# A change to a kernel

A Trainium2 kernel in raw Bass. Each change is traced through the code before it is run; then its result is given, and at the end why.

## The inputs

The reference program's inputs, by name, type and shape:

~~~text
x: float32 [8, 64, 512]
ctx_1024: float32 [8, 1601, 512]
mask_SxS2_ik0: int32 [64, 1601]
L0_xattn_Wq: float32 [512, 512]
L0_xattn_Wk: float32 [512, 512]
L0_xattn_Wv: float32 [512, 512]
L0_xattn_gru_wih: float32 [1536, 512]
L0_xattn_gru_whh: float32 [1536, 512]
L0_xattn_gru_bih: float32 [1536]
L0_xattn_gru_bhh: float32 [1536]
L0_xattn_slot_norm_w: float32 [512]
L0_xattn_input_norm_w: float32 [512]
L0_attn_ln_w: float32 [512]
L0_attn_ln_b: float32 [512]
L0_attn_A_log: float32 [512, 16]
L0_attn_B_mat: float32 [512, 16]
L0_attn_C_mat: float32 [512, 16]
L0_attn_D_vec: float32 [512]
L0_attn_out_w: float32 [512, 512]
L0_attn_out_b: float32 [512]
L0_attn_ln2_w: float32 [512]
L0_attn_ln2_b: float32 [512]
L0_attn_ffn1_w: float32 [2048, 512]
L0_attn_ffn1_b: float32 [2048]
L0_attn_ffn2_w: float32 [512, 2048]
L0_attn_ffn2_b: float32 [512]
L0_ffn_conv_w: float32 [512, 512, 3]
L0_ffn_conv_b: float32 [512]
L0_ffn_wqkv: float32 [1536, 512]
L0_ffn_bqkv: float32 [1536]
L0_ffn_wo: float32 [512, 512]
L0_ffn_bo: float32 [512]
L0_ffn_ln1_g: float32 [512]
L0_ffn_ln1_b: float32 [512]
L0_ffn_gate_w: float32 [512, 8]
L0_ffn_gate_b: float32 [8]
L0_ffn_w1: float32 [8, 512, 2048]
L0_ffn_b1: float32 [8, 2048]
L0_ffn_w2: float32 [8, 2048, 512]
L0_ffn_b2: float32 [8, 512]
L0_ffn_ln2_g: float32 [512]
L0_ffn_ln2_b: float32 [512]
L1_xattn_Wq: float32 [512, 512]
L1_xattn_bq: float32 [512]
L1_xattn_Wk: float32 [512, 512]
L1_xattn_bk: float32 [512]
L1_xattn_Wv: float32 [512, 512]
L1_xattn_bv: float32 [512]
L1_xattn_Wo: float32 [512, 512]
L1_xattn_bo: float32 [512]
L1_attn_Wq: float32 [512, 512]
L1_attn_bq: float32 [512]
L1_attn_Wk: float32 [512, 512]
L1_attn_bk: float32 [512]
L1_attn_Wv: float32 [512, 512]
L1_attn_bv: float32 [512]
L1_attn_Wo: float32 [512, 512]
L1_attn_bo: float32 [512]
L1_ffn_router_w: float32 [512, 8]
L1_ffn_w1: float32 [8, 512, 2048]
L1_ffn_w2: float32 [8, 2048, 512]
~~~

## The kernel

This version passes the check below. Parts that the changes do not touch are left out, as marked.

~~~python
import numpy as np
import concourse.bass as bass
from concourse import mybir
from contextlib import ExitStack, contextmanager
FP32, BF16, I32 = mybir.dt.float32, mybir.dt.bfloat16, mybir.dt.int32
FP32R = mybir.dt.float32r
ALU, ACT, AX = mybir.AluOpType, mybir.ActivationFunctionType, mybir.AxisListType
B, S, D = 8, 64, 512
T = B * S
P = 128
KC = D // P
M = 1601
MT = -(-M // P)
MP = MT * P
MLAST = M - (MT - 1) * P
HALF = [(0, 6), (6, MT - 6)]
H, HD = 16, 32
# ... lines 18 to 20 left out
CAP = T // E_
N_STATE = 16
RING = 4
MB = MP // 4
NEG = -1e30
AHEAD = 100
S1_TILES = ["wq", "wk", "wv"] + [f"{w}{g}" for g in (0, 2, 1) for w in ("whh", "wih")]
SMALL = [f"s1.{n}" for n in S1_TILES]
SMALL += ["s2.out"] + [f"s2.{w}{j}" for j in range(FS) for w in ("ffn1_", "ffn2_")]
SMALL += [f"s3.conv{k}" for k in range(3)] + ["s3.wq", "s3.wk", "s3.wv", "s3.wo"]
SMALL += ["s4.wq", "s4.wk", "s4.wv", "s4.wo", "s5.wq", "s5.wk", "s5.wv", "s5.wo"]
AT = {n: i for i, n in enumerate(SMALL)}
# ... lines 33 to 39 stand in the diff
    _n += _w
NVEC = _n
ROWS = [("gate_b", 8), ("bv3", D), ("bv4", D), ("bv5", D), ("iota_slot", D), ("iota_e", 4 * E_), ("in_last", 1)]
RAT, _n = {}, 0
for _k, _w in ROWS:
    RAT[_k] = _n
    _n += _w
NROW = _n
# ... lines 48 to 50 left out
        self.at, self.per = {}, {}
# ... lines 52 to 60 left out
    def step(self, name=None, by=1):
        return self.load(self.own_key, name, by)
    def same(self, name, other=None):
        self.new.at[name] = self.new.at[other] if other else (self.own_key, self.count[self.own_key], self.inside)
    def done(self, name, back=0):
        key, n, loop = self.marks.at.get(name, (self.own_key, 1, None))
        per, reps = self.marks.per.get((loop, key), (0, 1))
        if loop is None:
            return self.sems[key], n
        if loop == self.inside:
            assert n - per * back >= 0, (name, n, per)
            return self.sems[key], n - per * back + self.i * per
        return self.sems[key], n + per * (reps - 1)
# ... lines 74 to 81 left out
        self.new.at[name] = (key, self.count[key], loop)
    def own(self):
        n = self.count.get(self.own_key, 0)
        if self.inside is not None:
            n = n + self.i * self.marks.per.get((self.inside, self.own_key), (0, 1))[0]
        return self.sems[self.own_key], n
    @contextmanager
    def loop(self, eng, name, reps):
        before = dict(self.count)
# ... lines 91 to 104 left out
def build(nc, marks, new, t, stages=(1, 2, 3, 4, 5, 6)):
    ctx = ExitStack()
    with ctx:
        address = {}
        def sb(name, shape, dt=FP32):
            address[name] = nc.sbuf_base
            return ctx.enter_context(nc.sbuf_tensor(name, shape, dt))
        def part(name, of, k=0, n=D):
            return nc.alloc_sbuf_tensor_at(name, [P, KC, n], FP32R, offset=address[of] + round(4 * k * KC * D))
        X = sb("X", [P, KC, T])
        TS = [sb(f"T{k}", [P, KC, T]) for k in range(6)]
        ring = [sb(f"ring{s}", [P, KC, D]) for s in range(RING)]
        RA, RB, RC = (sb(n, [P, MT * D]) for n in ("RA", "RB", "RC"))
        n0 = HALF[0][1]
# ... lines 119 to 129 left out
        rows = sb("rows", [P, NROW])
# ... lines 131 to 135 left out
        rstd = sb("rstd", [P, T])
# ... lines 137 to 141 left out
        maskneg = sb("maskneg", [P, MP], BF16)
# ... lines 143 to 148 left out
        CL = [part("C_low0", "RA", 0, n0 * P), part("C_low1", "RA", n0 * P / D, HALF[1][1] * P)]
        CH = [part("C_high0", "T4", 0, n0 * P), part("C_high1", "T0", 0, HALF[1][1] * P)]
# ... lines 151 to 160 left out
        PS = ctx.enter_context(nc.psum_tensor("PS", [P, 8, 512], FP32))
        def v(name, c=0):
            k = VAT[name] + c
            return vec[:, k:k + 1]
# ... lines 165 to 167 left out
        block = ctx.enter_context(nc.Block())
        def bank(k, n=512):
            return PS[:, k, 0:n]
# ... lines 171 to 189 left out
        slot, before, place = {}, {}, 0
        last = [None] * RING
        for name, tile in order:
            if tile is None:
                place = -(-place // RING) * RING
# ... lines 195 to 230 left out
        def linear_pe(pe, at, tag, terms, banks, outs, after=(), chunks=None):
# ... lines 232 to 275 left out
        def by_group(a):
# ... lines 277 to 283 left out
        def norm_mean(pe, at, tag, x, after, k0=0):
# ... lines 285 to 294 left out
        def norm_scale(pe, at, tag, k0=0):
# ... lines 296 to 301 left out
        def norm_root(act, at, tag, eps):
            act.wait_ge(*at.done(f"{tag}.var"))
            act.activation(RSTD, PS[:, 6, P:2 * P], ACT.Sqrt, bias=v(eps)).then_inc(*at.step(f"{tag}.root"))
        def norm_act(act, at, tag, eps, xc):
            act.activation(unread[:, :], C["ident"][:, 0:1], ACT.Sqrt).then_inc(*at.step())
            for c in range(KC):
                act.wait_ge(*at.done(f"{tag}.centred.{c}"))
                act.activation(TS[5][:, c, :], xc[:, c, :], ACT.Square).then_inc(*at.step(f"{tag}.square.{c}"))
            norm_root(act, at, tag, eps)
        def norm_centre(dve, at, tag, x, xc, k0=0):
# ... lines 312 to 314 left out
            for c in range(KC):
                dve.tensor_tensor(by_group(xc[:, c, :]), by_group(x[:, c, :]), spread(k0), ALU.subtract).then_inc(*at.step(f"{tag}.centred.{c}"))
# ... lines 317 to 319 left out
        def norm_apply(dve, at, tag, xc, y, w=None, b=None, k0=0):
            dve.wait_ge(*at.done(f"{tag}.scale"))
# ... lines 322 to 332 left out
        def norm_dve(dve, at, tag, x, y, w=None, b=None, xc=None, k0=0):
# ... lines 334 to 367 left out
        def s1_pool(pool, at):
# ... lines 369 to 392 left out
            pool.wait_ge(*at.done("s1.wk"))
# ... lines 394 to 399 left out
            for it in range(3):
                L, N = f"s1.{it}", f"s1.{it + 1}"
# ... lines 402 to 441 left out
        def s1_pe(pe, at):
# ... lines 443 to 458 left out
            def product(oc):
                if oc == 0:
                    pe.wait_ge(*at.done("s1.wq"))
                    pe.wait_ge(*at.done("s1.wk"))
# ... lines 463 to 478 left out
            for it in range(3):
# ... lines 480 to 496 left out
                def transposes(b, h):
# ... lines 498 to 507 left out
                    mm.then_inc(*at.step(f"{L}.T{h}.{b}"))
# ... lines 509 to 530 left out
                def turn(b):
# ... lines 532 to 554 left out
                def recurrent(k, between=None):
                    w, tag, banks, first, last = GRU[k]
                    xh, xl, ready = (SLH, SLL, "state") if w[:3] == "whh" else (SNH, SNL, "update")
                    pe.wait_ge(*at.done(f"{L}.{w}.low"))
                    for oc in range(KC):
# ... lines 560 to 565 left out
                        for c in range(KC):
                            if oc == 0 and tag == "r":
                                pe.wait_ge(*at.done(f"{L}.{ready}.low{c}"))
# ... lines 569 to 618 left out
        def s1_act(act, at):
            def product_out(oc):
                act.wait_ge(*at.done(f"s1.G.{oc}"))
                act.activation(wt("s1.0.G")[:, oc, :], bank(PBANK[oc]), ACT.Copy, scale=v("slot_w", oc)).then_inc(*at.step(f"s1.G.{oc}.out"))
            def merged_out(j, kcs):
                g = GATES[j]
                for kc in kcs:
# ... lines 626 to 630 left out
                    act.activation(SPARE[j][kc], bank(MBANK[j][kc]).rearrange("p (c k) -> p c k", c=KC), ACT.Copy,
                                   scale=v("in_w", kc)).then_inc(*at.step(f"s1.m{g}.{kc}.out"))
# ... lines 633 to 635 left out
            def q_out(L, oc):
                act.wait_ge(*at.done(f"{L}.q.{oc}"))
                act.activation(SN[:, oc, :], bank(oc), ACT.Copy, scale=inws[:, oc:oc + 1]).then_inc(*at.step(f"{L}.q.{oc}.out"))
            def squares(b, h):
# ... lines 640 to 643 left out
                for m in range(m0, m0 + mt):
                    act.activation(unused[m % 2], cn(0, m), ACT.Square, accum_out=ssq[:, 0, m:m + 1]).then_inc(*at.step(f"s1.0.ssq.{b}"))
# ... lines 646 to 659 left out
            for it in range(3):
# ... lines 661 to 672 left out
                act.activation(rstd[:, :], bank(6), ACT.Sqrt, bias=v("eps6")).then_inc(*at.step(f"{L}.rms.root"))
                for oc in (1, 2, 3):
                    q_out(L, oc)
                def scores_out(b, h):
                    m0, mt = HALF[h]
                    act.wait_ge(*at.done(f"{L}.S{h}.{b}"))
                    if b:
                        act.wait_ge(*at.done(f"{L}.T{h}.{b - 1}"))
                    if h == 0:
                        act.activation(ss[:, 0:n0 * P].rearrange("p (a m) -> p a m", a=2),
                                       PS[:, 0:2, 0:n0 * S], ACT.Copy).then_inc(*at.step(f"{L}.S{h}.{b}.out"))
# ... lines 684 to 697 left out
                def high(k):
# ... lines 699 to 702 left out
                    act.activation(GH[k % 2][:, :, :], wt(w)[:, :, :], ACT.Copy).then_inc(*at.step(w + ".high"))
# ... lines 704 to 786 left out
            dve.tensor_tensor(kconv[:, :, 0:1], kconv[:, :, 0:1], vec[:, VAT["D"]:VAT["D"] + 4].unsqueeze(2), ALU.add).then_inc(*at.step("s2.response"))
            dve.wait_ge(*at.own())
        def s1_dve(dve, at):
# ... lines 790 to 794 left out
            def squares(b, h):
# ... lines 796 to 799 left out
                for m in range(m0, m0 + mt):
                    dve.wait_ge(*at.own())
                    dve.scalar_tensor_tensor(out=unused[2], in0=cn(1, m), scalar=1.0, in1=cn(1, m), op0=ALU.mult, op1=ALU.mult,
                                             accum_out=ssq[:, 1, m:m + 1]).then_inc(*at.step())
# ... lines 804 to 817 left out
            for it in range(3):
# ... lines 819 to 883 left out
                def low(k):
                    w = f"{L}.{GRU[k][0]}"
                    dve.wait_ge(*at.done(w + ".high"))
                    dve.tensor_tensor(ring_part[slot[w]][:, :, :], wt(w)[:, :, :], GH[k % 2][:, :, :].bitcast(FP32),
                                      ALU.subtract).then_inc(*at.step(w + ".low"))
# ... lines 889 to 897 left out
                for b in range(PAIRS):
# ... lines 899 to 911 left out
                    if b == PAIRS - 2:
                        if it == 0:
                            dve.wait_ge(*at.done(f"s1.m{GATES[1]}.stored"))
                        for c in range(KC):
                            dve.wait_ge(*at.done(f"{L}.state.high{c}"))
                            dve.tensor_tensor(SLL[:, c, :], SL[:, c, :], SLH[:, c, :].bitcast(FP32), ALU.subtract).then_inc(*at.step(f"{L}.state.low{c}"))
# ... lines 918 to 929 left out
                for c in range(KC):
                    dve.wait_ge(*at.done(f"{L}.update.high{c}"))
                    dve.tensor_tensor(SNL[:, c, :], UP[:, c, :], SNH[:, c, :].bitcast(FP32), ALU.subtract).then_inc(*at.step(f"{L}.update.low{c}"))
# ... lines 933 to 965 left out
        def expert_pe(pe, at, tag, w, ahead=None, between=None, turned={}):
            def hidden(s, k):
                pe.wait_ge(*at.done(w(k) + ".low"))
                for oc in range(KC):
# ... lines 970 to 973 left out
                    if (s, oc) in turned:
                        pe.wait_ge(*at.done(turned[s, oc]))
# ... lines 976 to 979 left out
            def output(s, k):
                pe.wait_ge(*at.done(w(k) + ".low"))
                for oc in range(KC):
                    if s == 0 and bank_reader.get(4 + oc):
                        pe.wait_ge(*at.done(bank_reader[4 + oc]))
                    for c in range(KC):
                        if oc == 0:
                            pe.wait_ge(*at.done(f"{tag}.h{s}.{c}.low"))
# ... lines 988 to 1002 left out
        def expert_high(act, at, w, k, ahead=None):
# ... lines 1004 to 1008 left out
            act.activation(high_at(k)[:, :, :], wt(w(k))[:, :, :], ACT.Copy).then_inc(*at.step(w(k) + ".high"))
        def expert_low(eng, at, w, k):
            eng.wait_ge(*at.done(w(k) + ".high"))
            eng.tensor_tensor(ring_part[slot[w(k)]][:, :, :], wt(w(k))[:, :, :], high_at(k)[:, :, :].bitcast(FP32),
                              ALU.subtract).then_inc(*at.step(w(k) + ".low"))
        def expert_act(act, at, tag, w, func, bias, raw, made, ahead=None, w_ahead=None, between=None):
            for k, x in enumerate(EXPERT):
# ... lines 1016 to 1028 left out
                for oc in range(KC):
                    act.wait_ge(*at.done(f"{tag}.h{s}.{oc}"))
                    if s:
                        act.wait_ge(*at.done(f"{tag}.h{s - 1}.{oc}.low"))
                    elif ahead:
                        act.wait_ge(*at.done(f"{ahead}.h3.{oc}.low"))
                    act.activation(raw[:, oc, :], bank(oc), func, bias=bias(4 * s + oc)).then_inc(*at.step())
                    act.activation(HH[s % 2][:, oc, :], bank(oc), func, bias=bias(4 * s + oc)).then_inc(*at.step(f"{tag}.h{s}.{oc}.out"))
                if between and k in between:
                    between[k]()
        def expert_dve(dve, at, tag, w, raw, made, between=None):
            for k, x in enumerate(EXPERT):
                if k + 1 < len(EXPERT) and k + 1 >= made:
                    expert_low(dve, at, w, k + 1)
                if x[0] == "a":
                    s = int(x[1])
                    for oc in range(KC):
                        dve.wait_ge(*at.done(f"{tag}.h{s}.{oc}.out"))
                        dve.tensor_tensor(HL[s % 2][:, oc, :], raw[:, oc, :], HH[s % 2][:, oc, :].bitcast(FP32),
                                          ALU.subtract).then_inc(*at.step(f"{tag}.h{s}.{oc}.low"))
                if between and k in between:
                    between[k]()
        def split_act(act, at, tag, x, ready, b):
            for c in range(KC):
                act.wait_ge(*at.done(f"{ready}.{c}"))
                act.activation(XH[:, c, :], x[:, c, :], ACT.Identity, bias=v(b, c)).then_inc(*at.step(f"{tag}.high{c}"))
        def split_dve(dve, at, tag, x, b):
            for c in range(KC):
                dve.wait_ge(*at.done(f"{tag}.high{c}"))
# ... lines 1058 to 1097 left out
        def s2_act(act, at):
# ... lines 1099 to 1102 left out
            act.activation(RSTD2, RSTD2, ACT.Sqrt, bias=v("eps5")).then_inc(*at.step("s2.ln1.root"))
            diagonals_act(act, at, range(EARLY, len(lag_groups)))
            for c in CONV_PE:
                act.wait_ge(*at.done(f"s2.lags.{c}.{S // LAGS - 1}"))
                n = pe_from[c] * S
                act.activation(Y2[:, c, n:T], bank(c)[:, n:T], ACT.Silu).then_inc(*at.step())
# ... lines 1109 to 1181 left out
        def values_of(pe, at, tag, V, bp):
            for g in range(KC):
# ... lines 1184 to 1190 left out
                mm.then_inc(*at.step(f"{tag}.T{bp}.{g}"))
# ... lines 1192 to 1194 left out
            for g in range(KC):
                pe.wait_ge(*at.done(f"{tag}.T{bp}.{g}.out"))
# ... lines 1197 to 1202 left out
        def attn_act(act, at, tag):
            def exps(bp):
                act.wait_ge(*at.done(f"{tag}.sub{bp}"))
                act.activation(raw5[bp % 2], raw5[bp % 2], ACT.Exp, scale=HD ** -0.5).then_inc(*at.step(f"{tag}.exp{bp}"))
            exps(0)
            exps(1)
            for bp in range(NBP):
                for g in range(KC):
                    act.wait_ge(*at.done(f"{tag}.T{bp}.{g}"))
                    if bp:
                        act.wait_ge(*at.done(f"{tag}.O{bp - 1}"))
                    act.activation(PT[:, g, :], bank(4 + g % 3), ACT.Copy).then_inc(*at.step(f"{tag}.T{bp}.{g}.out"))
                if bp + 2 < NBP:
                    exps(bp + 2)
        def attn_dve(dve, at, tag, O, mask, values):
            def maxima(bp):
                x, m = raw5[bp % 2], peak[bp % 2]
                ps = PS[:, 0:G, 0:KC * S].rearrange("p a (g k) -> p a g k", k=S)
                dve.wait_ge(*at.done(f"{tag}.S{bp}"))
                if bp >= 2:
                    dve.wait_ge(*at.done(f"{tag}.p{bp - 2}"))
                if mask:
                    dve.tensor_tensor(x.rearrange("p (a g) k -> p a (g k)", a=G), PS[:, 0:G, 0:KC * S],
                                      causal.rearrange("p g k -> p (g k)").unsqueeze(1).broadcast_to([P, G, KC * S]), ALU.add).then_inc(*at.step(f"{tag}.raw{bp}"))
                    dve.wait_ge(*at.own())
                    dve.tensor_reduce(m, x, AX.X, ALU.max).then_inc(*at.step())
                    dve.wait_ge(*at.own())
                    dve.tensor_tensor(x, x, m.unsqueeze(2).broadcast_to([P, H, S]), ALU.subtract).then_inc(*at.step(f"{tag}.sub{bp}"))
                    return
                dve.tensor_reduce(m.rearrange("p (a g) -> p a g", a=G), ps, AX.X, ALU.max).then_inc(*at.step())
                dve.wait_ge(*at.own())
                dve.tensor_tensor(x.rearrange("p (a g) k -> p a g k", a=G), ps,
                                  m.rearrange("p (a g) -> p a g", a=G).unsqueeze(3).broadcast_to([P, G, KC, S]), ALU.subtract).then_inc(*at.step(f"{tag}.sub{bp}"))
                at.same(f"{tag}.raw{bp}", f"{tag}.sub{bp}")
            def normalise(bp):
# ... lines 1238 to 1243 left out
                if bp >= 2:
                    dve.wait_ge(*at.done(f"{tag}.T{bp - 2}.3"))
# ... lines 1246 to 1264 left out
        def values_pe(pe, at, tag, w, x, banks, tts=range(T // P)):
# ... lines 1266 to 1277 left out
        def values_dve(dve, at, tag, V, bias, banks, tts=range(T // P)):
            for tt in tts:
                dve.wait_ge(*at.done(f"{tag}.{tt}"))
                dve.tensor_tensor(V[:, tt, :], bank(banks[tt % len(banks)]), row(bias, D), ALU.add).then_inc(*at.step(f"{tag}.{tt}.out"))
# ... lines 1282 to 1316 left out
        def gate_dve(dve, at, tag, bias, k):
            bc = lambda a: a.unsqueeze(2).broadcast_to([P, 4, E_])
            dve.wait_ge(*at.done(f"{tag}.logits"))
            dve.tensor_tensor(ga, gate_logits(k), row(bias, E_).unsqueeze(1).broadcast_to([P, 4, E_]), ALU.add).then_inc(*at.step(f"{tag}.logits.out"))
# ... lines 1321 to 1330 left out
        def high_part(act, at, w, high):
            act.wait_ge(*at.done(w))
            act.activation(high[:, :, :], wt(w)[:, :, :], ACT.Copy).then_inc(*at.step(w + ".high"))
        def low_part(eng, at, w, high):
            eng.wait_ge(*at.done(w + ".high"))
            eng.tensor_tensor(ring_part[slot[w]][:, :, :], wt(w)[:, :, :], high[:, :, :].bitcast(FP32), ALU.subtract).then_inc(*at.step(w + ".low"))
        def inner(xp, c):
            return xp[:, c, :, 1:S + 1]
        def linear3_pe(pe, at, tag, w, banks):
            pe.wait_ge(*at.done(w + ".low"))
            for oc in range(KC):
                if bank_reader.get(banks[oc]):
                    pe.wait_ge(*at.done(bank_reader[banks[oc]]))
                for c in range(KC):
                    if oc == 0:
                        pe.wait_ge(*at.done(f"s3.x3.low{c}"))
# ... lines 1347 to 1350 left out
        def s3_pool(pool, at):
# ... lines 1352 to 1366 left out
            pool.dma_start(PB, gates_out.unsqueeze(0).broadcast_to([P, E_, T])).then_inc(*at.load("gates_spread", "s3.pb"))
            for i in range(1, E_):
                expert_low(pool, at, MOE(i), 0)
        def s3_pe(pe, at):
# ... lines 1371 to 1384 left out
            pe.wait_ge(*at.done("s3.conv0.low"))
            for c in range(KC):
                pe.wait_ge(*at.done(f"s3.xp.low{c}"))
# ... lines 1388 to 1390 left out
            for k in (1, 2):
                pe.wait_ge(*at.done(f"s3.conv{k}.low"))
# ... lines 1393 to 1426 left out
        def s3_act(act, at):
# ... lines 1428 to 1430 left out
            for c in range(KC):
                act.wait_ge(*at.done(f"s3.ln.done.{c}"))
                act.activation(inner(XPH, c), TS[0][:, c, :].rearrange("p (b s) -> p b s", b=B), ACT.Copy).then_inc(*at.step(f"s3.xp.high{c}"))
            high_part(act, at, "s3.wq", W3H["s3.wq"])
            high_part(act, at, "s3.wk", W3H["s3.wk"])
            for c in range(KC):
                act.wait_ge(*at.done(f"s3.cv.{c}"))
                act.activation(X3[:, c, :], bank(c), ACT.Identity, bias=v("conv_b", c)).then_inc(*at.step())
                act.activation(X3H[:, c, :], bank(c), ACT.Identity, bias=v("conv_b", c)).then_inc(*at.step(f"s3.cv.{c}.out"))
# ... lines 1440 to 1454 left out
        def s3_dve(dve, at):
            def padded_low(c):
                dve.wait_ge(*at.done(f"s3.xp.high{c}"))
                dve.tensor_tensor(inner(XPL, c), TS[0][:, c, :].rearrange("p (b s) -> p b s", b=B), inner(XPH, c).bitcast(FP32),
                                  ALU.subtract).then_inc(*at.step(f"s3.xp.low{c}"))
            norm_centre(dve, at, "s3.ln", X, TS[0])
            norm_inverse(dve, at, "s3.ln")
            dve.wait_ge(*at.done("s3.ln.scale"))
            for c in range(KC):
                dve.tensor_tensor(by_group(TS[0][:, c, :]), by_group(TS[0][:, c, :]), spread(4), ALU.mult).then_inc(*at.step(f"s3.ln.done.{c}"))
# ... lines 1465 to 1468 left out
            for c in range(KC):
                dve.wait_ge(*at.done(f"s3.cv.{c}.out"))
                dve.tensor_tensor(X3L[:, c, :], X3[:, c, :], X3H[:, c, :].bitcast(FP32), ALU.subtract).then_inc(*at.step(f"s3.x3.low{c}"))
# ... lines 1472 to 1484 left out
            for i in range(E_):
# ... lines 1486 to 1489 left out
                for c in range(KC):
                    dve.wait_ge(*at.done(f"{L}.y{c}"))
                    to = tmp if i else acc
# ... lines 1493 to 1505 left out
            for c in range(KC):
                dve.tensor_tensor(X[:, c, :], X[:, c, :], acc[:, c, :], ALU.add).then_inc(*at.step(f"x3.{c}"))
            at.same("x3")
        KT = RC[:, 0:KC * MP].rearrange("p (g m) -> p g m", g=KC)
# ... lines 1510 to 1515 stand in the diff
        turned = [PTs[:, 0:4, :], PTs[:, 4:8, :],
                  TS[5][:, 2, :].rearrange("p (m q) -> p m q", q=P), TS[5][:, 3, :].rearrange("p (m q) -> p m q", q=P)]
        least4 = [[misc[:, 4 + 4 * a + 2 * q:6 + 4 * a + 2 * q] for q in (0, 1)] for a in (0, 1)]
        total4 = [[misc[:, 12 + 2 * a + q:13 + 2 * a + q] for q in (0, 1)] for a in (0, 1)]
        TG = [(k, min(4, MT - k)) for k in range(0, MT, 4)]
        NG = len(TG)
        BLOCKS = KC * NG * 2
        TBANK = [4, 5, 7]
        BY_DVE = [5, 7]
        SCALE = HD ** -0.5
# ... lines 1526 to 1533 stand in the diff
            pool.memset(KT[:, :, n0 * P + M1:MP], 0.0).then_inc(*at.step("s4.pad"))
            for b in range(B):
                N, L = f"s4.{b}", f"s4.{b - 1}"
                m0, mt = HALF[0]
# ... lines 1538 to 1543 left out
                pool.tensor_copy(CH[0][:, :, :], CT[0][:, :, :]).then_inc(*at.step(f"{N}.high0"))
                pool.wait_ge(*at.own())
                pool.tensor_tensor(CL[0][:, :, :], CT[0][:, :, :], CH[0][:, :, :].bitcast(FP32), ALU.subtract).then_inc(*at.step(f"{N}.low0"))
                m0, mt = HALF[1]
                if b:
                    pool.wait_ge(*at.done(f"{L}.t{BLOCKS - 1}"))
                pool.dma_start(CT[1][:, :, :], t["ctxT"][b, :, :, m0 * P:(m0 + mt) * P]).then_inc(*at.load("ctxT_loaded01", f"{N}.ct1"))
        def s4_pe(pe, at):
            norm_pe(pe, at, "s4.ln", X, chunk_steps("x3.") if 3 in stages else ["x"])
            linear_pe(pe, at, "s4.q", [("s4.wq", N4)], (0, 1, 2, 3), range(KC), chunks="s4.ln.done")
# ... lines 1554 to 1561 stand in the diff
                        n = 2 * oc + j
                        m = slice(*KCOLS[h][j])
                        w = m.stop - m.start
                        if n >= 4:
                            pe.wait_ge(*at.done(f"{N}.K{h}.{n - 4}.out"))
                        elif h:
                            pe.wait_ge(*at.done(f"{N}.K0.{n + 4}.out"))
# ... lines 1569 to 1578 stand in the diff
                m0, mt = HALF[h]
                for j in js:
                    if j >= 2:
                        pe.wait_ge(*at.done(f"{N}.V{h}.{j - 2}.out"))
                    elif h:
                        pe.wait_ge(*at.done(f"{N}.V0.{HALF[0][1] - 2 + j}.out"))
                    elif b:
                        pe.wait_ge(*at.done(f"s4.{b - 1}.t{BLOCKS - 2 + j}.out"))
                    for c in range(KC):
                        k, m = 4 + (m0 + j) % 2, slice(j * P, (j + 1) * P)
                        pe.matmul(bank(k), CH[h][:, c, m], wvh[:, c, :], start=(c == 0), stop=False)
                        pe.matmul(bank(k), CH[h][:, c, m], wvl[:, c, :], start=False, stop=False)
                        mm = pe.matmul(bank(k), CL[h][:, c, m], wvh[:, c, :], start=False, stop=(c == KC - 1))
                    mm.then_inc(*at.step(f"{N}.V{h}.{j}"))
                if js[-1] == mt - 1:
                    at.same(f"{N}.V{h}", f"{N}.V{h}.{mt - 1}")
            def scores(b, g, h):
                N = f"s4.{b}"
                if g == 0 and h == 0:
# ... lines 1598 to 1613 stand in the diff
                s = (g * NG + k) * 2 + q
                if s == 2:
                    if b:
                        pe.wait_ge(*at.done(f"s4.{b - 1}.t{BLOCKS - 3}.out"))
                else:
                    free = f"{N}.t{s - 3}.out" if s >= 3 else f"{N}.V1.{HALF[1][1] - 1}.out"
                    for due in at.last(free, *([f"{N}.p{g}.{q}"] if k == 0 else [])):
                        pe.wait_ge(*due)
                for j in range(n):
                    mm = pe.transpose(PS[:, TBANK[s % 3], j * P:(j + 1) * P], prob[2 * (g % 2) + q][:, (m0 + j) * P:(m0 + j + 1) * P], C["ident"])
                mm.then_inc(*at.step(f"{N}.t{s}"))
            def values(b, g, k):
                N = f"s4.{b}"
                m0, n = TG[k]
                s = (g * NG + k) * 2
                if k == 0 and (g or b):
                    pe.wait_ge(*at.done(f"{N}.o{g - 1}.out" if g else f"s4.{b - 1}.o{KC - 1}.out"))
                for due in at.last(f"{N}.t{s}.out", f"{N}.t{s + 1}.out"):
# ... lines 1632 to 1640 stand in the diff
                vals(b, 0, range(HALF[0][1]))
                keys(b, 1)
                vals(b, 1, range(0, 1))
                scores(b, 0, 0)
                vals(b, 1, range(1, 4))
                scores(b, 0, 1)
                vals(b, 1, range(4, HALF[1][1]))
# ... lines 1648 to 1667 left out
            N = f"s4.{B - 1}"
# ... lines 1669 to 1674 left out
        def turn_wait(eng, at, b, s):
            eng.wait_ge(*at.done(f"s4.{b}.t{s}"))
            n = TG[s % (2 * NG) // 2][1]
            return turned[s % 4][:, 0:n, :], PS[:, TBANK[s % 3], 0:n * P].rearrange("p (m q) -> p m q", q=P)
        def s4_act(act, at):
            norm_act(act, at, "s4.ln", "eps5", TS[0])
            act.wait_ge(*at.done("s4.wk"))
            if before_wk_high:
                act.wait_ge(*at.done(before_wk_high + ".used"))
            act.activation(W4["wk"][0][:, :, :], wt("s4.wk")[:, :, :], ACT.Copy).then_inc(*at.step("s4.wk.high"))
            linear_out(act, at, "s4.q", (0, 1, 2, 3), range(KC), lambda ps, c: act.activation(Q4[:, c, :], ps, ACT.Identity, bias=v("bq4", c)))
            act.wait_ge(*at.done("s4.wv"))
            act.activation(W4["wv"][0][:, :, :], wt("s4.wv")[:, :, :], ACT.Copy).then_inc(*at.step("s4.wv.high"))
            act.wait_ge(*at.done("s4.flag"))
            def keys_out(b, h):
                N = f"s4.{b}"
                m0, mt = HALF[h]
                for n in range(8):
# ... lines 1693 to 1699 stand in the diff
            def exps(b, g, q):
                N = f"s4.{b}"
                x = prob[2 * (g % 2) + q]
                act.wait_ge(*at.done(f"{N}.m{g}.1.{q}"))
                act.activation(x, x, ACT.Exp, bias=least4[g % 2][q][:, 1:2], scale=-1.0,
                               accum_out=total4[g % 2][q]).then_inc(*at.step(f"{N}.exp{g}.{q}"))
            def turn_out(b, s):
                to, of = turn_wait(act, at, b, s)
                act.activation(to, of, ACT.Copy).then_inc(*at.step(f"s4.{b}.t{s}.out"))
# ... lines 1709 to 1719 left out
        def s4_dve(dve, at):
# ... lines 1721 to 1724 left out
            dve.wait_ge(*at.own())
            dve.tensor_scalar(maskneg[:, :], keep, -NEG, NEG, ALU.mult, ALU.add).then_inc(*at.step())
            dve.tensor_reduce(flag, keep, AX.X, ALU.max).then_inc(*at.step("s4.flag"))
            norm_dve(dve, at, "s4.ln", X, N4, xc=N4)
# ... lines 1729 to 1746 stand in the diff
                dve.reciprocal(sm, sm).then_inc(*at.step())
                dve.wait_ge(*at.own())
                dve.tensor_scalar(x, x, sm, flag, ALU.mult, ALU.mult).then_inc(*at.step(f"s4.{b}.p{g}.{q}"))
            def values_in(b, h, js):
                N = f"s4.{b}"
                m0, mt = HALF[h]
                for j in js:
                    dve.wait_ge(*at.done(f"{N}.V{h}.{j}"))
                    dve.tensor_tensor(VT[:, m0 + j, :], bank(4 + (m0 + j) % 2), row("bv4", D), ALU.add).then_inc(*at.step(f"{N}.V{h}.{j}.out"))
                    if h == 0 and j < KC:
                        dve.wait_ge(*at.done(f"{N}.high1.{j}"))
                        dve.tensor_tensor(CL[1][:, j, :], CT[1][:, j, :], CH[1][:, j, :].bitcast(FP32), ALU.subtract).then_inc(*at.step(f"{N}.low1"))
            def turn_out(b, s):
                to, of = turn_wait(dve, at, b, s)
                dve.tensor_copy(to, of).then_inc(*at.step(f"s4.{b}.t{s}.out"))
            def out(b, g):
                N = f"s4.{b}"
# ... lines 1764 to 1795 stand in the diff
                    turn_out(b, g * 2 * NG + BY_DVE[1])
                    if g + 1 < KC:
                        normalise(b, g + 1, 1)
                out(b, KC - 1)
            for c in range(KC):
                dve.wait_ge(*at.done(f"s4.wo_.{c}"))
                dve.scalar_tensor_tensor(out=X[:, c, :], in0=bank(c), scalar=v("bo4", c), in1=X[:, c, :],
                                             op0=ALU.add, op1=ALU.add).then_inc(*at.step(f"s4.wo_.{c}.out"))
            at.same("x4", "s4.wo_.3.out")
        N5, Q5, K5, V5, O5 = TS[0], TS[1], TS[2], TS[3], TS[4]
        trig = RC[:, 4200:4200 + 2 * T].rearrange("p (a s) -> p a s", a=2)
        def rotate_pe(pe, at, tag, x, of, cs, k0):
            for c in cs:
                pe.wait_ge(*at.done(f"{of}.{c}.out"))
# ... lines 1810 to 1859 left out
                dve.scalar_tensor_tensor(out=X[:, c, :], in0=bank(c), scalar=v("bo5", c), in1=X[:, c, :],
                                             op0=ALU.add, op1=ALU.add).then_inc(*at.step(f"s5.o.{c}.out"))
# ... lines 1862 to 1877 left out
        def s6_pe(pe, at):
# ... lines 1879 to 1908 left out
            turn = [0]
# ... lines 1910 to 2069 left out
        def _(sync):
# ... lines 2071 to 2073 left out
            for name, tile in order:
# ... lines 2075 to 2086 left out
                    source = t["tiles"][tile] if isinstance(tile, int) else scratch[("s1.G", "s1.m0", "s1.m1", "s1.m2").index(tile)]
# ... lines 2088 to 2098 left out
                else:
                    for n, (j, x, k) in enumerate(ORDER6):
                        if n < AHEAD6:
                            sync.wait_ge(*at.done(home6[n][2]))
                        else:
                            jj, xx, kk = ORDER6[n - AHEAD6]
                            sync.wait_ge(*at.done(f"s6.w{jj}.{xx}.{kk}.used"))
# ... lines 2106 to 2121 left out
        def _(act):
            at = Steps(sems, "scalar_done", marks, new)
            act.wait_ge(*at.done("x"))
            act.activation(rstd[:, 2 * P:2 * P + 1], C["ident"][:, 0:1], ACT.Copy).then_inc(*at.step(by=AHEAD))
# ... lines 2126 to 2145 left out
def _tiles(w, n=None):
    a, b = w.shape[0] // D, w.shape[1] // D
    return w.reshape(a, KC, P, b, D).transpose(0, 3, 2, 1, 4).reshape(a * b, P, KC, D)
def layout(i):
    f = lambda n: np.asarray(i[n])
    feat = lambda a: a.reshape(T, D).T.reshape(KC, P, T).transpose(1, 0, 2)
    ctx = np.zeros((B, MP, D), np.float32)
    ctx[:, :M] = f("ctx_1024")
    g, a0, f0 = "L0_xattn_", "L0_attn_", "L0_ffn_"
    tiles = [f(g + "Wq"), f(g + "Wk"), f(g + "Wv")]
    for k in (0, 2, 1):
        tiles += [f(g + "gru_whh")[k * D:(k + 1) * D].T, f(g + "gru_wih")[k * D:(k + 1) * D].T]
    tiles += [f(a0 + "out_w").T]
    for j in range(FS):
# ... lines 2160 to 2166 stand in the diff
               ln_b=a0 + "ln_b", D=a0 + "D_vec", out_b=a0 + "out_b", ln2_w=a0 + "ln2_w", ln2_b=a0 + "ln2_b",
               ffn1_b=a0 + "ffn1_b", ffn2_b=a0 + "ffn2_b", conv_b=f0 + "conv_b", bqkv=f0 + "bqkv", bo3=f0 + "bo",
# ... lines 2169 to 2174 stand in the diff
                           rep(np.arange(D, dtype=np.float32)), rep(np.tile(np.arange(E_, dtype=np.float32), 4)),
                           (np.arange(P)[:, None] < MLAST).astype(np.float32)], axis=1)
    gates = np.stack([f(f0 + "gate_w").reshape(KC, P, E_), f("L1_ffn_router_w").reshape(KC, P, E_)]).transpose(2, 0, 1, 3)
    gates = np.pad(gates.reshape(P, -1), ((0, 0), (0, HD - E_)))
    abc = np.stack([f(a0 + n).reshape(KC, P, N_STATE) for n in ("A_log", "B_mat", "C_mat")]).transpose(2, 0, 1, 3).reshape(P, 3, -1)
    r = np.arange(P)
    rot = np.zeros((P, P), np.float32)
    rot[r[1::2], r[::2]] = -1
    rot[r[::2], r[1::2]] = 1
    squares = np.stack([np.eye(P), np.full((P, P), 1 / D), np.ones((P, P)), np.where(r[None] % S <= r[:, None] % S, 0, NEG), np.where(r[None] % S <= r[:, None] % S, 0, NEG),
                        r[:, None] < r[None], rot]).astype(np.float32)
    ang = np.outer(np.arange(S, dtype=np.float32), (1.0 / np.float32(10000.0) ** (np.arange(0, HD, 2, dtype=np.float32) / HD)))
    ang = np.tile(ang[:, (r % HD) // 2].T, (1, B)).astype(np.float32)
    mask = np.zeros((P, MP), np.int32)
# ... lines 2189 to 2192 left out
        "tiles": np.stack([_tiles(w)[0] for w in tiles]),
# ... lines 2194 to 2214 left out
~~~

## The check

Each version is built for the chip and then run in the instruction-level simulator with its race detector on. The run must end, and the outputs must be finite and agree with the reference within bounds. A version can fail by a data race, a semaphore race, a deadlock, NaN or inf, wrong values, a read of memory that it has not written, or a refusal by the build. The simulator fills memory that was never written with NaN and refuses most reads of bytes that still belong to an earlier tile.

## Change 1, to the kernel above

~~~diff
--- before.py
+++ after.py
@@ -33,7 +33,7 @@
 VECS = [("slot_w", 4), ("in_w", 4), ("bih", 12), ("bhh", 12), ("ln_w", 4), ("ln_b", 4), ("D", 4), ("out_b", 4),
         ("ln2_w", 4), ("ln2_b", 4), ("ffn1_b", 16), ("ffn2_b", 4), ("conv_b", 4), ("bqkv", 12), ("bo3", 4),
         ("ln1_g", 4), ("ln1_b", 4), ("ln2_g", 4), ("ln2b3", 4), ("b1", 16 * E_), ("b2", 4 * E_),
-        ("bq4", 4), ("bk4", 4), ("bo4", 4), ("bq5", 4), ("bk5", 4), ("bo5", 4), ("eps5", 1), ("eps6", 1)]
+        ("bq4", 4), ("bk4", 4), ("bk4s", 4), ("bo4", 4), ("bq5", 4), ("bk5", 4), ("bo5", 4), ("eps5", 1), ("eps6", 1)]
 VAT, _n = {}, 0
 for _k, _w in VECS:
     VAT[_k] = _n
@@ -1510,6 +1510,7 @@
         VT = RB[:, 0:MT * D].rearrange("p (m d) -> p m d", d=D)
         N4, Q4, O4 = TS[0], TS[2], TS[3]
         QS = TS[1][:, 3, 0:KC * S].rearrange("p (g q) -> p g q", g=KC)
+        QSB = TS[1][:, 3, KC * S:2 * KC * S].rearrange("p (g q) -> p g q", g=KC)
         keep, flag = PTs[:, :, :].rearrange("p m k -> p (m k)"), misc[:, 0:1]
         ra_pr = RA[:, KC * n0 * P:KC * n0 * P + 2 * MP].rearrange("p (a m) -> p a m", a=2)
         prob = [PR[:, 0, :], PR[:, 1, :], ra_pr[:, 0, :], ra_pr[:, 1, :]]
@@ -1526,8 +1527,15 @@
         W4 = {}
         if 4 in stages:
             W4 = {"wk": (ring_part[slot["s4.wo"]], ring_part[slot["s4.wk"]]), "wv": (ring_part[slot["s4.wq"]], ring_part[slot["s4.wv"]])}
+        WRAP = [nc.alloc_sbuf_tensor_at("wrapped_high", [P, KC, P], FP32R, offset=-(-address["rows"] // 32) * 32 + 4 * RAT["bv3"]),
+                nc.alloc_sbuf_tensor_at("wrapped_low", [P, KC, P], FP32R, offset=-(-address["rstd"] // 32) * 32)]
         M1 = (M - HALF[1][0] * P + 1) // 2 * 2
         KCOLS = [[(0, n0 * S), (n0 * S, n0 * P)], [(0, HALF[1][1] * S), (HALF[1][1] * S, M1)]]
+        def head4(g, p, u):
+            return 8 * (g // 2) + 4 * u + 2 * (g % 2) + p
+        def scored(r):
+            w0, w1 = n0 * S, HALF[1][1] * S
+            return [(r * w0, w0), (n0 * P + r * w1, w1)]
         def s4_pool(pool, at):
             if 3 in stages:
                 pool.wait_ge(*at.done("s3.x5"))
@@ -1554,8 +1562,14 @@
             for due in at.last("s4.wk.low", "s4.wv.low", *(f"s4.q.{c}.out" for c in range(KC))):
                 pe.wait_ge(*due)
             (wkh, wkl), (wvh, wvl) = W4["wk"], W4["wv"]
+            def key_columns(w, wrapped, c, oc, h):
+                if h and oc == KC - 1:
+                    return wrapped[:, c, :]
+                return w[:, c, oc * P + h * S:(oc + 1) * P + h * S]
             def keys(b, h):
                 N = f"s4.{b}"
+                if b == 0 and h:
+                    pe.wait_ge(*at.done("s4.wrapped"))
                 pe.wait_ge(*at.done(f"{N}.low{h}"))
                 for oc in range(KC):
                     for j in (0, 1):
@@ -1569,10 +1583,10 @@
                         elif b:
                             pe.wait_ge(*at.done(f"s4.{b - 1}.m{KC - 1}.1.{n // 2}"))
                         for c in range(KC):
-                            f = slice(oc * P, (oc + 1) * P)
-                            pe.matmul(bank(n % 4, w), wkh[:, c, f], CH[h][:, c, m], start=(c == 0), stop=False)
-                            pe.matmul(bank(n % 4, w), wkh[:, c, f], CL[h][:, c, m], start=False, stop=False)
-                            mm = pe.matmul(bank(n % 4, w), wkl[:, c, f], CH[h][:, c, m], start=False, stop=(c == KC - 1))
+                            high, low = key_columns(wkh, WRAP[0], c, oc, h), key_columns(wkl, WRAP[1], c, oc, h)
+                            pe.matmul(bank(n % 4, w), high, CH[h][:, c, m], start=(c == 0), stop=False)
+                            pe.matmul(bank(n % 4, w), high, CL[h][:, c, m], start=False, stop=False)
+                            mm = pe.matmul(bank(n % 4, w), low, CH[h][:, c, m], start=False, stop=(c == KC - 1))
                         mm.then_inc(*at.step(f"{N}.K{h}.{n}"))
             def vals(b, h, js):
                 N = f"s4.{b}"
@@ -1598,16 +1612,17 @@
                     pe.wait_ge(*at.done(f"{N}.qs"))
                     pe.wait_ge(*at.done("s4.pad"))
                     pe.wait_ge(*at.done(f"{N}.K1.7.out"))
-                for turn, heads in enumerate(((0, 1, 2, 3), (1, 0, 3, 2))):
-                    for a in heads:
-                        q, jj = a // 2, (a % 2) ^ turn
-                        if not turn and a % 2 == 0 and (g or h):
-                            pe.wait_ge(*at.done(f"{N}.m{g}.0.{q}" if h else f"{N}.m{g - 1}.1.{q}"))
-                        r, j = slice(a * HD, (a + 1) * HD), 2 * h + jj
-                        mm = pe.matmul(PS[(a % 2) * S:(a % 2 + 1) * S, 2 * q + jj, 0:MB], QS[r, g, :], KT[r, g, j * MB:(j + 1) * MB],
-                                       start=True, stop=True)
-                        if turn and a % 2 == 0:
-                            mm.then_inc(*at.step(f"{N}.S{g}.{h}.{q}"))
+                for p in (0, 1):
+                    if g or h:
+                        pe.wait_ge(*at.done(f"{N}.m{g}.0.{p}" if h else f"{N}.m{g - 1}.1.{p}"))
+                    for late, (m, w) in enumerate(scored(h)):
+                        for u in (0, 1):
+                            block = 4 * (g // 2) + 2 * u + g % 2
+                            place = (block - late) % 8
+                            r = slice(place % 2 * S + p * HD, place % 2 * S + (p + 1) * HD)
+                            mm = pe.matmul(PS[u * S:(u + 1) * S, 2 * p + late, 0:w], (QSB if late else QS)[r, place // 2, :], KT[r, place // 2, m:m + w],
+                                           start=True, stop=True)
+                    mm.then_inc(*at.step(f"{N}.S{g}.{h}.{p}"))
             def transposes(b, g, k, q):
                 N = f"s4.{b}"
                 m0, n = TG[k]
@@ -1632,9 +1647,11 @@
                     pe.wait_ge(*due)
                 for j in range(n):
                     for q in (0, 1):
-                        f = (2 * g + q) * S
-                        mm = pe.matmul(PS[q * S:(q + 1) * S, 6, 0:P], VT[:, m0 + j, f:f + S], turned[(s + q) % 4][:, j, :],
-                                       start=(m0 + j == 0), stop=(m0 + j == MT - 1))
+                        f = [slice(head4(g, q, u) * HD, (head4(g, q, u) + 1) * HD) for u in (0, 1)]
+                        for u in (0, 1):
+                            a = 2 * q + u
+                            mm = pe.matmul(PS[a * HD:(a + 1) * HD, 6, 0:P], VT[:, m0 + j, f[u]], turned[(s + q) % 4][:, j, :],
+                                           start=(m0 + j == 0), stop=(m0 + j == MT - 1))
                 mm.then_inc(*at.step(f"{N}.v{g}.{k}"))
             keys(0, 0)
             for b in range(B):
@@ -1693,7 +1710,7 @@
                     c0, c1 = KCOLS[h][n % 2]
                     act.wait_ge(*at.done(f"{N}.K{h}.{n}"))
                     act.activation(KT[:, n // 2, m0 * P + c0:m0 * P + c1], bank(n % 4, c1 - c0),
-                                       ACT.Identity, bias=v("bk4", n // 2)).then_inc(*at.step(f"{N}.K{h}.{n}.out"))
+                                       ACT.Identity, bias=v("bk4s" if h else "bk4", n // 2)).then_inc(*at.step(f"{N}.K{h}.{n}.out"))
                     if h == 0 and n >= KC:
                         act.wait_ge(*at.done(f"{N}.ct1"))
                         act.activation(CH[1][:, n - KC, :], CT[1][:, n - KC, :], ACT.Copy).then_inc(*at.step(f"{N}.high1.{n - KC}"))
@@ -1729,18 +1746,23 @@
             for w in ("wk", "wv"):
                 dve.wait_ge(*at.done(f"s4.{w}.high"))
                 dve.tensor_tensor(W4[w][1][:, :, :], wt(f"s4.{w}")[:, :, :], W4[w][0][:, :, :].bitcast(FP32), ALU.subtract).then_inc(*at.step(f"s4.{w}.low"))
+            dve.wait_ge(*at.own())
+            for to, of in zip(WRAP, W4["wk"]):
+                dve.tensor_copy(to[:, :, 0:S], of[:, :, D - S:D].bitcast(FP32)).then_inc(*at.step())
+                dve.tensor_copy(to[:, :, S:P], of[:, :, 0:S].bitcast(FP32)).then_inc(*at.step("s4.wrapped"))
             for c in range(KC):
                 dve.wait_ge(*at.done(f"s4.q.{c}.out"))
-            def maxima(b, g, h, q):
+            def maxima(b, g, h):
                 N, a = f"s4.{b}", g % 2
-                dve.wait_ge(*at.done(f"{N}.S{g}.{h}.{q}"))
-                if h:
-                    dve.wait_ge(*at.done(f"{N}.m{g}.0.{q}"))
-                cols = slice(2 * h * MB, 2 * (h + 1) * MB)
-                dve.tensor_tensor_reduce(out=prob[2 * a + q][:, cols].rearrange("p (j m) -> p j m", m=MB),
-                                         in0=PS[:, 2 * q:2 * q + 2, 0:MB], in1=maskneg[:, cols].rearrange("p (j m) -> p j m", m=MB),
-                                         scale=-SCALE, scalar=least4[a][q][:, 0:1] if h else 3e38, op0=ALU.add, op1=ALU.min,
-                                         accum_out=least4[a][q][:, h:h + 1]).then_inc(*at.step(f"{N}.m{g}.{h}.{q}"))
+                for late, (m, w) in enumerate(scored(h)):
+                    for p in (0, 1):
+                        low = least4[a][p]
+                        dve.wait_ge(*at.done(f"{N}.S{g}.{h}.{p}"))
+                        if h or late:
+                            dve.wait_ge(*at.done(f"{N}.m{g}.{h}.{p}" if late else f"{N}.m{g}.0.{p}"))
+                        dve.tensor_tensor_reduce(out=prob[2 * a + p][:, m:m + w], in0=PS[:, 2 * p + late, 0:w], in1=maskneg[:, m:m + w],
+                                                 scale=-SCALE, scalar=low[:, 1 - late:2 - late] if h or late else 3e38, op0=ALU.add, op1=ALU.min,
+                                                 accum_out=low[:, late:late + 1]).then_inc(*at.step(f"{N}.m{g}.{h}.{p}"))
             def normalise(b, g, q):
                 x, sm = prob[2 * (g % 2) + q], total4[g % 2][q]
                 dve.wait_ge(*at.done(f"s4.{b}.exp{g}.{q}"))
@@ -1764,32 +1786,32 @@
                 dve.wait_ge(*at.done(f"{N}.v{g}.{NG - 1}"))
                 for q in (0, 1):
                     for r in (0, 1):
-                        k = q * S + r * HD
+                        k = (2 * q + r) * HD
                         dve.tensor_copy(O4[k:k + HD, g, b * S:(b + 1) * S], PS[k:k + HD, 6, r * S:(r + 1) * S]).then_inc(*at.step(f"{N}.o{g}.out"))
             for b in range(B):
                 if b:
                     dve.wait_ge(*at.done(f"s4.{b - 1}.S3.1.1"))
-                dve.tensor_copy(QS, Q4[:, :, b * S:(b + 1) * S]).then_inc(*at.step(f"s4.{b}.qs"))
+                q4 = Q4[:, :, b * S:(b + 1) * S]
+                dve.tensor_copy(QS, q4).then_inc(*at.step())
+                dve.tensor_copy(QSB[0:S, :, :], q4[S:P, :, :]).then_inc(*at.step())
+                dve.tensor_copy(QSB[S:P, 0:KC - 1, :], q4[0:S, 1:KC, :]).then_inc(*at.step())
+                dve.tensor_copy(QSB[S:P, KC - 1, :], q4[0:S, 0, :]).then_inc(*at.step(f"s4.{b}.qs"))
                 values_in(b, 0, range(HALF[0][1]))
                 values_in(b, 1, range(0, 1))
-                maxima(b, 0, 0, 0)
-                maxima(b, 0, 0, 1)
+                maxima(b, 0, 0)
                 values_in(b, 1, range(1, 4))
-                maxima(b, 0, 1, 0)
-                maxima(b, 0, 1, 1)
+                maxima(b, 0, 1)
                 values_in(b, 1, range(4, 6))
                 normalise(b, 0, 0)
                 normalise(b, 0, 1)
                 values_in(b, 1, range(6, HALF[1][1]))
                 for g in range(KC):
                     if g + 1 < KC:
-                        maxima(b, g + 1, 0, 0)
-                        maxima(b, g + 1, 0, 1)
+                        maxima(b, g + 1, 0)
                     if g:
                         out(b, g - 1)
                     if g + 1 < KC:
-                        maxima(b, g + 1, 1, 0)
-                        maxima(b, g + 1, 1, 1)
+                        maxima(b, g + 1, 1)
                     turn_out(b, g * 2 * NG + BY_DVE[0])
                     if g + 1 < KC:
                         normalise(b, g + 1, 0)
@@ -2160,7 +2182,8 @@
         tiles += [f(a0 + "ffn1_w")[j * D:(j + 1) * D].T, f(a0 + "ffn2_w")[:, j * D:(j + 1) * D].T]
     tiles += [f(f0 + "conv_w")[:, :, k].T for k in range(3)]
     tiles += [f(f0 + "wqkv")[k * D:(k + 1) * D].T for k in range(3)] + [f(f0 + "wo").T]
-    tiles += [f("L1_xattn_" + n) for n in ("Wq", "Wk", "Wv", "Wo")] + [f("L1_attn_" + n).T for n in ("Wq", "Wk", "Wv", "Wo")]
+    by_group = f("L1_xattn_Wo").reshape(2, 2, 2, 2, HD, D).transpose(0, 2, 3, 1, 4, 5).reshape(D, D)
+    tiles += [f("L1_xattn_" + n) for n in ("Wq", "Wk", "Wv")] + [by_group] + [f("L1_attn_" + n).T for n in ("Wq", "Wk", "Wv", "Wo")]
     experts = lambda w1, w2: np.stack([np.concatenate([(_tiles(w1[x]) if ab == "a" else _tiles(w2[x]))[int(s):int(s) + 1]
                                        for ab, s in ("a0", "a1", "b0", "a2", "b1", "a3", "b2", "b3")]) for x in range(E_)])
     src = dict(slot_w=g + "slot_norm_w", in_w=g + "input_norm_w", bih=g + "gru_bih", bhh=g + "gru_bhh", ln_w=a0 + "ln_w",
@@ -2169,6 +2192,7 @@
                ln1_g=f0 + "ln1_g", ln1_b=f0 + "ln1_b", ln2_g=f0 + "ln2_g", ln2b3=f0 + "ln2_b", b1=f0 + "b1", b2=f0 + "b2",
                bq4="L1_xattn_bq", bk4="L1_xattn_bk", bo4="L1_xattn_bo", bq5="L1_attn_bq", bk5="L1_attn_bk", bo5="L1_attn_bo")
     eps = {"eps5": np.full((P, 1), 1e-5, np.float32), "eps6": np.full((P, 1), 1e-6, np.float32)}
+    eps["bk4s"] = np.roll(f("L1_xattn_bk"), -S).reshape(-1, P).T
     vecs = np.concatenate([eps[n] if n in eps else f(src[n]).reshape(-1, P).T for n, _ in VECS], axis=1)
     rep = lambda a: np.broadcast_to(a, (P, a.shape[-1]))
     rows = np.concatenate([rep(f(f0 + "gate_b")), rep(f(f0 + "bqkv")[2 * D:]), rep(f("L1_xattn_bv")), rep(f("L1_attn_bv")),
~~~

### Trace

1. The hunks in order.
 - VECS: adds `bk4s` (4 columns), which grows `vec` by 16 bytes per partition.
 - `QSB`: a second 256-element piece of `TS[1][:, 3]`.
 - `WRAP`: two [P, 4, 128] FP32R views placed over `rows` (from `bv3`) and `rstd`; new helpers `head4` and `scored`.
 - `keys`: `key_columns` and a wait on `s4.wrapped`.
 - `scores`: new heads, widths and banks.
 - `values`: four M=32 outputs in bank 6.
 - `keys_out`: bias `bk4s` for half 1.
 - DVE: wrapped copies; `maxima` loses its q argument and does four reductions per call.
 - `out`: `k` respelled, with the same values.
 - b loop: four query copies; new `maxima` calls.
 - `layout`: permuted Wo and the rolled bias.

2. Sizes. M=1601 gives MT=13, MP=1664, HALF=[(0,6),(6,7)], n0=6. `scored(0)` is [(0,384),(768,448)] and `scored(1)` is [(384,384),(1216,448)]; 1216+448=1664, so all columns are covered once. Widths 384 and 448 fit a 512-word bank. The first score at g=0, h=0 reads half-1 keys at 768:1216, and the printed wait on `K1.7.out` stands before it. The pad columns have `s4.pad`. This closes.

3. Are shifted keys and queries consistent? Half 1 takes weight columns `oc*128+64` up to `(oc+1)*128+64`: 64:192, 192:320, 320:448, and for oc=3 the wrapped 448:512 then 0:64. `to[:, :, 0:S]` comes from `D-S:D` and the rest from 0:S, which matches. Position block i therefore holds feature block (i+1)%8. `np.roll(bk, -64)` puts bias feature j+64 at j, the same shift. The score uses `place = (block - late) % 8`, the same shift again. `QSB[0:S, c]` holds feature block 2c+1, and `QSB[S:P, c]` holds 2c+2, with c=3 wrapping to 0. Both sides agree.

4. Row tiles within a bank. For g=0, p=0, late=0: blocks 0 and 2, places 0 and 2, so rows 0:32 for both u and outputs at partitions 0:64 and 64:128 of bank 0. For late=1: places 7 and 1, so rows 64:96 for both, bank 1. For g=3, p=1, late=0: blocks 5 and 7, rows 96:128 for both, bank 2. One bank is thus written from one row tile in a group, which is the case the Trainium skill's PSUM page permits with different column tiles. A later group waits on the reader's mark. No conflict is found here.

5. Values and output. `head4(g,q,u)` = 8(g//2)+4u+2(g%2)+q is 2*block+q, matching the score's feature 64*block+32p. For g=1, q=0, u=1 it is head 6. The output goes to partitions (2q+u)*32, and columns u*64 hold that head's queries, since score output partitions are u*64. `out` reads k=(2q+r)*32 with columns r*64, which agrees. `by_group` axes after the transpose are (g//2, g%2, p, u, HD), which gives row order g, then 2p+u. Consistent.

6. Wrapped tiles. Each needs 4*128*4=2048 bytes; `bv3` is 512*4 and `rstd` is 512*4. The `rows` address is rounded up to 32; whether `address["rows"]` is already a multiple of 32 depends on lines left out. PE waits for `s4.wrapped` before its first half-1 keys. The DVE copies follow `wait_ge(own())` after the low parts. The last use of `bv3` and `rstd` before this is in omitted lines.

7. How do marks behave when a name is stepped several times? `step` hands the name to `load`, which records it in `self.new.at`, an overwrite, and `done` reads `self.marks.at`, a different table. PE code waits on DVE names that its own block does not create, so `marks` is the table filled by an earlier traversal. Could an omitted line retain the first occurrence instead? `f"{N}.low1"` is stepped for j=0..3, and PE's single wait on `low1` stands for all four chunks of `CL[1]`; `o{g}.out` likewise covers four copies. The name therefore means the last increment.

8. Apply this to `maxima(0, 0, 0)`. The order is (late 0, p 0), (late 0, p 1), (late 1, p 0), (late 1, p 1). Each steps `s4.0.m0.0.{p}` on DVE's own semaphore. Let the own count be n before the call. The increments are n+1 for (0,0), n+2 for (0,1), n+3 for (1,0), n+4 for (1,1). Final marks: `m0.0.0` is n+3, `m0.0.1` is n+4.
 At late=1, p=0 the code executes `dve.wait_ge(*at.done(f"{N}.m{g}.{h}.{p}" if late else ...))`. With late=1 the name is `s4.0.m0.0.0`, so the wait is for n+3. Only n+2 increments have been issued on this semaphore by then. The third comes from the `tensor_tensor_reduce` placed directly after this wait.

9. Could anything else supply n+3? The key is `own_key`, DVE's own done semaphore. The b and g loops are Python loops with no `at.loop` printed around them, so neither `back` nor `self.i` shifts the count; `done` returns plain n+3. If the body were inside a runtime loop, `n - per*0 + i*per` would still be the same trip's final value. No other engine steps DVE's own key. The wait cannot be met.
 For comparison, the h=1, late=0 wait is on `m{g}.0.{p}`, fully stepped by the earlier call, and would be fine; only the late=1 waits name themselves. The old code's wait was on `m{g}.0.{q}` from the h=1 call only, a different name.

10. Consequence on the other engines. PE waits on `m0.0.0` for `scores(0,0,1)`, also n+3, and never gets it. ACT waits on `m0.1.0` for `exps` and stops too. Nothing reorders on the DVE: the Trainium skill's TensorE page has its queue strict FIFO, and the stuck wait precedes the increment in the stream.

11. Weighing. The shifted layout, the row tiles and the head permutation hold up. The overlay on `rows` is a possible fault that depends on unseen alignment. The self-wait in `maxima` is met at the first batch, first group, first half, on every schedule. The forecast is that the run stops there with DVE, PE and ACT all waiting.

Verdict before the run: it deadlocks (chance of passing: 4 in 100).

### Result

The version deadlocked.

~~~text
DeadlockException: Deadlock detected!
simulate(): machine quiescent with 54 timeline(s) still parked — deadlock:
  core 0 I-11697: parked on SemWait { wait: SyncWait { sync_type: semaphore, id: 102, ant_name: Some("vector_done"), wait_mode: sem_ge_imm, wait_value: Some(1166), wait_reg: None }, receive_overhead_ns: 29 }
  core 0 I-21395: parked on SemWait { wait: SyncWait { sync_type: semaphore, id: 102, ant_name: Some("vector_done"), wait_mode: sem_ge_imm, wait_value: Some(1164), wa
~~~

## Trying a fix

Steps 8 and 9 found it: `maxima` waits on its own later mark. In the cut message, `vector_done` 1164 is likely `s4.0.m0.0.0`; two counts on, 1166 fits PE's `V1.1.out` wait in `vals`. The late=0 increment needs its own name; the final name must stay for PE and ACT.

~~~diff
--- before.py
+++ after.py
@@ -1760,8 +1760,8 @@
                         dve.wait_ge(*at.done(f"{N}.S{g}.{h}.{p}"))
                         if h or late:
-                            dve.wait_ge(*at.done(f"{N}.m{g}.{h}.{p}" if late else f"{N}.m{g}.0.{p}"))
+                            dve.wait_ge(*at.done(f"{N}.m{g}.{h}.{p}.early" if late else f"{N}.m{g}.0.{p}"))
                         dve.tensor_tensor_reduce(out=prob[2 * a + p][:, m:m + w], in0=PS[:, 2 * p + late, 0:w], in1=maskneg[:, m:m + w],
                                                  scale=-SCALE, scalar=low[:, 1 - late:2 - late] if h or late else 3e38, op0=ALU.add, op1=ALU.min,
-                                                 accum_out=low[:, late:late + 1]).then_inc(*at.step(f"{N}.m{g}.{h}.{p}"))
+                                                 accum_out=low[:, late:late + 1]).then_inc(*at.step(f"{N}.m{g}.{h}.{p}" if late else f"{N}.m{g}.{h}.{p}.early"))
             def normalise(b, g, q):
                 x, sm = prob[2 * (g % 2) + q], total4[g % 2][q]
~~~

With n=1161, the two late waits of the first call become 1162 and 1163, both already issued, and cover the write of `low[:, 0:1]` that they read. The marks for PE and ACT keep their values, 1164 and 1165, so no count moves. What remains is what the deadlock hid: the later uses of the bytes under the `WRAP` overlay, the later uses of `prob`, and the values. The printed arithmetic supports them, so passing is likely. Chance of passing: 86 in 100.

The patched version passed the check.

The pass confirms that the self-wait was the only fault the check met; the patched version was not run on a chip. The patch cures it: the `late` wait now means the first pass's increment, still orders the read of `low` after its write, and adds no count. It gives up no part of the change. The try names ACT wrongly beside 1164 and 1165: those are the h=0 marks, on which PE and the DVE's own h=1 pass wait, while ACT's printed `exps` waits on `m{g}.1.{q}`, whose count the patch leaves alone too. The other hunks ran only together, so none is proven alone.

## Why change 1 failed

The code's rule is that `done` yields the last count recorded under a name. It comes from `step`, which hands the name to `load`, and from the recorded table that `done` reads. A wait on a name that an engine places between two of its own steps of that name therefore waits for that engine's own later instruction.

Before the change each `m{g}.{h}.{q}` was stepped once, and DVE's wait named only the finished h=0 pass. On a chip nothing was run, but by the code the same wait would hang it.

The trace in hindsight. The forecast was right, and by the real cause: step 8 decided it, with a late wait for n+3 against n+2 issued.

Step 10 is false where it says that PE waits on `m0.0.0` for `scores(0,0,1)`. `vals(b, 1, range(1, 4))` comes before that call, and its j=3 waits on `V1.1.out`, n+5, so PE parks there. ACT's place in step 10 rests on left-out lines.

Step 7 inferred the last-count meaning from other names; the message's values fit it. Step 6's doubt about rounding at `rows` rested on left-out lines; the patched version keeps that overlay and passes, so it broke nothing in the simulator.

To carry over. When a change makes one wait name cover several increments in program order, check each wait on that name placed between them: if the name resolves to the last count, an engine can wait for its own later instruction.
